# A change to a kernel

A Trainium2 kernel in raw Bass. Each change is traced through the code before it is run; then its result is given, and at the end why.

## The inputs

From the reference program:

~~~python
kernel_name = 'mk_gnn_ffn_d2_gnn_r32_84ba40'
~~~

The reference program's inputs, by name, type and shape:

~~~text
x: float32 [3125, 256]
src: int32 [50000]
dst: int32 [50000]
edge_attr_3: float32 [50000, 3]
edge_weight: float32 [50000]
L0_gnn_weight: float32 [256, 256]
L0_gnn_learnable_diag: float32 [256]
L0_gnn_bias: float32 [256]
L0_ffn_gate_w: float32 [256, 16]
L0_ffn_gate_b: float32 [16]
L0_ffn_w1: float32 [16, 256, 512]
L0_ffn_b1: float32 [16, 512]
L0_ffn_w2: float32 [16, 512, 256]
L0_ffn_b2: float32 [16, 256]
L0_ffn_gamma: float32 [256]
L0_ffn_beta: float32 [256]
L1_gnn_W: float32 [256, 256]
L1_gnn_a_src: float32 [8, 32]
L1_gnn_a_dst: float32 [8, 32]
L1_gnn_edge_W: float32 [256, 3]
L1_gnn_edge_b: float32 [256]
L1_gnn_bias: float32 [256]
L1_ffn_W1: float32 [256, 1024]
L1_ffn_b1: float32 [1024]
L1_ffn_Wg: float32 [1024, 8]
L1_ffn_bg: float32 [8]
L1_ffn_Wd: float32 [8, 1024, 256]
L1_ffn_bd: float32 [8, 256]
~~~

## The kernel

This version passes the check below. Parts that the changes do not touch are left out, as marked.

~~~python
import concourse.bass as bass
from concourse import mybir
from concourse.alu_op_type import AluOpType as ALU
from contextlib import ExitStack, contextmanager
F32 = mybir.dt.float32
I32 = mybir.dt.int32
BF16 = mybir.dt.bfloat16
ACT = mybir.ActivationFunctionType
AX = mybir.AxisListType.X
P = 128
N = 3125
C = 256
KC = C // P
NT = (N + P - 1) // P
NPAD = NT * P
E = 50000
EP, EJ = 125, 400
# ... lines 18 to 24 left out
H, D = 8, 32
E0, F0 = 16, 512
E1, F1 = 8, 1024
FC0, FC1 = F0 // P, F1 // P
S0 = (2 * NPAD + E0 * (P - 1)) // P
S1 = (NPAD + E1 * (P - 1)) // P
# ... lines 31 to 33 left out
BG = 4
# ... lines 35 to 41 left out
        self.eng, self.sem, self.base, self.n = eng, sem, 0, 0
# ... lines 43 to 46 left out
    def turn(self, i, per):
        self.start, self.per = (self.base + self.n if not hasattr(self, "start") else self.start), per
        self.base, self.n = self.start + i * per, 0
# ... lines 50 to 53 left out
class Pool_:
    def __init__(self, nc, ctx, tag):
        self.nc, self.ctx, self.tag = nc, ctx, tag
    def sb(self, name, shape, dt=F32):
        return self.ctx.enter_context(self.nc.sbuf_tensor(f"{self.tag}_{name}", shape, dt))
    def ps(self, name, shape, dt=F32):
        return self.ctx.enter_context(self.nc.psum_tensor(f"{self.tag}_{name}", shape, dt))
    def sem(self, name):
        sem = self.nc.alloc_semaphore(f"{self.tag}_{name}")
        self.ctx.callback(spent.append, sem)
        return sem
# ... lines 65 to 69 left out
def bc(ap, at, n):
    shape = list(ap.shape)
    ap = ap.unsqueeze(at)
    return ap.broadcast_to(shape[:at] + [n] + shape[at:])
# ... lines 74 to 86 left out
        def _(pool):
            nc.gpsimd.iota(cst["iota"][:], pattern=[[1, P]], base=0, channel_multiplier=0,
                           allow_small_or_imprecise_dtypes=True).then_inc(s_pool, 1)
            nc.gpsimd.iota(ip[:], pattern=[[0, 1]], base=0, channel_multiplier=1,
                           allow_small_or_imprecise_dtypes=True).then_inc(s_pool, 1)
        @block.vector
        def _(dve):
            link = Chain(dve, s_chain)
            dve.wait_ge(s_pool, 2)
            link(nc.vector.tensor_scalar(cst["lower"][:], cst["iota"][:], ip[:, 0:1], None, ALU.is_gt))
            link(nc.vector.tensor_scalar(cst["ident"][:], cst["iota"][:], ip[:, 0:1], None, ALU.is_equal))
            link(nc.vector.tensor_copy(cst["identb"][:], cst["ident"][:]))
            link(nc.vector.memset(cst["ones"][:], 1.0))
# ... lines 100 to 113 left out
    ends, base, cmp, at, start = (w[m] for m in ("ends", "base", "cmp", "at", "start"))
# ... lines 115 to 129 left out
    count, before = a.sb("count", [P, 2, K]), a.sb("before", [P, K])
    src, dst, nxt = (a.sb(m, [P, EJ], I32) for m in ("src", "dst", "nxt"))
    ew, attr, part, down = a.sb("ew", [P, EJ]), a.sb("attr", [P, EJ, 3]), a.sb("part", [P, EJ], I32), a.sb("down", [P, EJ])
# ... lines 133 to 135 left out
    wide = [a.sb(f"wide{k}", [P, 2, P]) for k in range(3)]
# ... lines 137 to 143 left out
    turned, pos_ps, row_ps = a.ps("turned", [P, 512]), a.ps("pos", [P, 512]), [a.ps(f"row{k}", [P, 512]) for k in range(2)]
    s_chain, s_count, s_sums, s_fill, s_tail, s_rec = (a.sem(m) for m in ("chain", "count", "sums", "fill", "tail", "rec"))
    s_edge, s_over, s_act, s_std, s_wide, s_row, s_seen = (
        a.sem(m) for m in ("edge", "over", "act", "std", "wide", "row", "seen"))
    s_wn, s_bias, s_turned, s_enc, s_zero, s_split, s_out = (
        a.sem(m) for m in ("wn", "bias", "turned", "enc", "zero", "split", "out"))
    s_src, s_dst, s_in, s_next, s_falls, s_fell, s_clear, s_keys, s_of, s_pos, s_none = (
        a.sem(m) for m in ("src", "dst", "in", "next", "falls", "fell", "clear", "keys", "of", "pos", "none"))
# ... lines 152 to 266 left out
                last = nc.tensor.transpose(turned[0:3, o * P:(o + 1) * P], wn[:, o, :], cst["ident"][:])
# ... lines 268 to 273 left out
                last = nc.tensor.matmul(pos_ps[:EP, 0:EJ], cst["ident"][:EP, 0:EP], seen[:EP, k, :],
                                        start=(k == 0), stop=(k == K - 1))
# ... lines 276 to 321 left out
    part, digit, pos = a.sb("part", [P, EJ], I32), a.sb("digit", [P, EJ]), a.sb("pos", [P, EJ], I32)
    before, count, total, base = (a.sb(m, [P, NT]) for m in ("before", "count", "total", "base"))
# ... lines 324 to 327 left out
    s_chain, s_count, s_sums, s_back, s_begin = (a.sem(m) for m in ("chain", "count", "sums", "back", "begin"))
# ... lines 329 to 370 left out
        def _(pe):
            with guarded(pe, only_if):
                for d, (shift, K) in enumerate(digits):
                    pe.wait_ge(s_count, d + 1)
                    nc.tensor.matmul(below_ps[:, 0:K], cst["lower"][:EP, :], count[:EP, 0:K], start=True, stop=True)
                    nc.tensor.matmul(total_ps[:, 0:K], cst["ones"][:EP, :], count[:EP, 0:K], start=True, stop=True).then_inc(s_sums, 1)
# ... lines 377 to 391 left out
        def _(sp):
            with guarded(sp, only_if):
                for d in range(len(digits)):
                    for s in range(2):
                        sp.wait_ge(s_free[s], (d + 1) * turns * 16 * B)
                    if d + 1 < len(digits):
                        sp.dma_start(rec[:EP], table[0:E].rearrange("(p j) r -> p j r", p=EP)).then_inc(s_back, 16)
                        sp.wait_ge(s_back, 16 * (d + 1))
def message_rows(nc, a, A, cst, n, tab1, starts, buckets, gbs, dump, mtab, etab, segtab, ix1, penn, wts, s_w1, s_wts,
                 x, mean, scale, agg):
    H8 = H
    RO, RL, ES, SR = 4, 7, 8, 3 * BG
    RS, late, AHEAD = RO + RL, E0 // 2, 3
# ... lines 405 to 424 left out
     s_line, s_seg, s_back, s_isend, s_cnt, s_penn, s_clear, s_lines) = (a.sem(m) for m in (
         "chain", "ix", "hot", "turned", "hott", "eth", "mm", "rw", "id", "go", "fields", "rcb", "rct", "place", "prep",
         "line", "seg", "back", "isend", "cnt", "penn", "clear", "lines"))
    s_shift, s_n, s_agg, s_here, s_sum, s_took, s_bias = (
        a.sem(m) for m in ("shift", "n", "agg", "here", "sum", "took", "bias"))
    s_rows = [a.sem(f"rows{s}") for s in range(RS)]
    s_tile, s_free = [a.sem(f"tile{s}") for s in range(8)], [a.sem(f"free{s}") for s in range(RS)]
    s_store, s_segst = [a.sem(f"store{s}") for s in range(ES)], [a.sem(f"segst{s}") for s in range(2)]
    rows = sorted1[:].rearrange("p g (q r) -> p g q r", r=8)
# ... lines 434 to 436 left out
        at = groups(t)
# ... lines 438 to 570 left out
                V.tensor_tensor(x[:, i, :], x[:, i, :], wts["bi"][:], ALU.add).then_inc(s_bias, 1)
# ... lines 572 to 750 left out
TURNS = NT // TB
HW = H * (D + 1)
HR = C + H
HN = C + H
HP = C + 2 * H
# ... lines 756 to 761 left out
    row_broadcast(sp, wts["bi"][:], A["L0_gnn_bias"], sem)
# ... lines 763 to 777 left out
    def stats(self, link, V, i, row):
        link(V.bn_stats(self.st[:, i, :], row))
    def variance(self, link, V, c):
        at = self.of(c)
# ... lines 782 to 790 left out
        at = self.of(c)
# ... lines 792 to 794 left out
        at = self.of(c)
        dve.wait_ge(self.s_std, c + 1)
        link(V.reciprocal(self.t0[:, at], self.t0[:, at]))
    def apply(self, V, i, to, row):
        return V.tensor_scalar(to, row, self.mean[:, i:i + 1], self.t0[:, i:i + 1], ALU.subtract, ALU.mult)
def nodes0(nc, a, cst, wts, s_wts, x, n, agg, ntab, logits):
    two = range(2)
    xs, xt = [a.sb(f"xs{s}", [P, C]) for s in two], [a.sb(f"xt{s}", [P, C]) for s in two]
    nn, xg = [a.sb(f"nn{s}", [P, TB, C]) for s in two], [a.sb(f"xg{s}", [P, C]) for s in two]
    p_t, p_o, p_g = ([a.ps(f"{m}{s}", [P, 512]) for s in two] for m in ("p_t", "p_o", "p_g"))
    p_l, p_b = a.ps("p_l", [P, 512]), a.ps("p_b", [P, 512])
    norm = Norm(a, "norm")
    s_chain, s_dg, s_xs, s_t, s_xt, s_o, s_up, s_n, s_g, s_xg, s_l, s_took, s_b, s_b1 = (a.sem(m) for m in (
        "chain", "dg", "xs", "t", "xt", "o", "up", "n", "g", "xg", "l", "took", "b", "b1"))
    s_store = [a.sem(f"store{s}") for s in two]
    AHEAD, BEHIND = 2, 8
    with nc.Block() as block:
        @block.sync
        def _(sp):
            for c in range(TURNS):
                sp.wait_ge(s_n, (c + 1) * TB)
                sp.dma_start(ntab[c * TB * P:(c + 1) * TB * P].rearrange("(t p) c -> p t c", p=P),
                             nn[c % 2][:]).then_inc(s_store[c % 2], 16)
            for k in two:
                sp.wait_ge(s_store[k], 16 * ((TURNS - k + 1) // 2))
        @block.vector
        def _(dve):
# ... lines 822 to 832 left out
            def normalized(c):
                norm.scale(dve, link, V, c)
                if c >= 2:
                    dve.wait_ge(s_store[c % 2], 16 * (c // 2))
                    dve.wait_ge(s_g, (c - 1) * TB)
                for b in range(TB):
                    norm.apply(V, c * TB + b, nn[c % 2][:, b, :], x[:, c * TB + b, :]).then_inc(s_n, 1)
# ... lines 840 to 860 left out
        def _(pe):
            T = nc.tensor
            def turn(i):
                pe.wait_ge(s_xs, i + 1)
                if i >= 2:
                    pe.wait_ge(s_xt, i - 1)
                for k in range(KC):
                    last = T.transpose(p_t[i % 2][:, k * P:(k + 1) * P], xs[i % 2][:, k * P:(k + 1) * P], cst["ident"][:])
                last.then_inc(s_t, 1)
# ... lines 870 to 963 left out
            def _(act):
                act.wait_ge(s_arg, 1)
                to = top[1] if ranks == 2 else logits
                nc.scalar.activation(to[:], to[:], ACT.Exp).then_inc(s_exp, 1)
def route(nc, a, cst, keys, ranks, K, S, experts, gather_at, scatter_at, first_load=None):
    J = ranks * NT
# ... lines 970 to 972 left out
    before, count, groups, ends, base = (a.sb(m, [P, K]) for m in ("before", "count", "groups", "ends", "base"))
    ti, posf, posi, part = a.sb("ti", [P, K], I32), a.sb("posf", [P, J]), a.sb("posi", [P, J], I32), a.sb("part", [P, J], I32)
# ... lines 975 to 980 left out
    at, late = a.sb("at", [P, S]), a.sb("late", [P, S])
    below_ps, total_ps, p_code = a.ps("below", [P, 512]), a.ps("total", [P, 512]), a.ps("p_code", [P, 512])
    s_pool, s_chain, s_count, s_sums, s_hot, s_code = (a.sem(m) for m in ("pool", "chain", "count", "sums", "hot", "code"))
    with nc.Block() as block:
        @block.gpsimd
        def _(pool):
            nc.gpsimd.iota(column[:], pattern=[[1, J]], base=0, channel_multiplier=0,
                           allow_small_or_imprecise_dtypes=True).then_inc(s_pool, 1)
            nc.gpsimd.iota(spare[:], pattern=[[P, S]], base=ranks * NPAD, channel_multiplier=1,
                           allow_small_or_imprecise_dtypes=True).then_inc(s_pool, 1)
        @block.sync
        def _(sp):
            if first_load is not None:
                first_load(sp)
        @block.vector
        def _(dve):
# ... lines 997 to 1021 left out
            for i in range(PARTS):
# ... lines 1023 to 1028 left out
                V.tensor_tensor(hot[i % 2][:], bc(cst["iota"][:], 1, JP), bc(lane[:, js], 2, P), ALU.is_equal).then_inc(s_hot, 1)
# ... lines 1030 to 1043 left out
        def _(pe):
            pe.wait_ge(s_count, 1)
            nc.tensor.matmul(below_ps[:, 0:K], cst["lower"][:], count[:], start=True, stop=True)
            nc.tensor.matmul(total_ps[:, 0:K], cst["ones"][:], count[:], start=True, stop=True).then_inc(s_sums, 1)
            for i in range(PARTS):
                pe.wait_ge(s_hot, i + 1)
                for j in range(JP):
                    last = nc.tensor.matmul(p_code[:, 0:3 * S], hot[i % 2][:, j, :], code[i % 2][:, j].rearrange("p k s -> p (k s)"),
# ... lines 1052 to 1059 stand in the diff
    xt, ht = [a.sb(f"xt{s}", [P, C]) for s in two], [a.sb(f"ht{s}", [P, FC, P]) for s in two]
    turned, y = [a.ps(f"turned{s}", [P, 512]) for s in two], [a.ps(f"y{s}", [P, 512]) for s in two]
    hidden = [a.ps(f"hidden{s}", [P, HB * 512]) for s in two]
# ... lines 1063 to 1076 stand in the diff
            def gather(t):
                if t >= RS:
                    pool.wait_ge(s_turned, t - RS + 1)
                    pool.sem_inc(s_go, 1)
# ... lines 1081 to 1113 stand in the diff
            for s in slots:
                pool.wait_ge(s_out[s], 16 * ((tiles - s + RS - 1) // RS))
        @block.vector
        def _(dve):
            V = nc.vector
            def expert(t):
                return dve.value_load(experts[0:1, t:t + 1], min_val=0, max_val=count - 1)
            def first_weights(t, e):
                if t:
                    dve.wait_ge(s_hidden, t)
                V.tensor_copy(own1[:], w1[:, bass.ds(e, 1)].rearrange("p a k f -> p (a k) f")).then_inc(s_own1, 1)
                if t >= 2:
                    dve.wait_ge(s_ht, t - 1)
                V.tensor_copy(bias[t % 2][:], b1t[:, bass.ds(e, 1), :].rearrange("p a f -> p (a f)")).then_inc(s_bias, 1)
            def second_weights(t, e):
                if t:
                    dve.wait_ge(s_y, t)
                V.tensor_copy(own2[:], w2[:, bass.ds(e, 1)].rearrange("p a f c -> p (a f) c")).then_inc(s_own2, 1)
            def emit(t, e):
                dve.wait_ge(s_y, t + 1)
# ... lines 1134 to 1170 stand in the diff
            def turn(t):
                pe.wait_ge(s_rows[t % RS], 16 * (t // RS + 1))
                if t >= 2:
                    pe.wait_ge(s_xt, t - 1)
                for k in range(KC):
                    last = T.transpose(turned[t % 2][:, k * P:(k + 1) * P], rows[t % RS][:, k * P:(k + 1) * P], cst["ident"][:])
# ... lines 1177 to 1184 stand in the diff
                    for k in range(KC):
                        last = T.matmul(hidden[t % 2][:, f * P:(f + 1) * P], own1[:, k, f * P:(f + 1) * P],
                                        xt[t % 2][:, k * P:(k + 1) * P], start=(k == 0), stop=(k == KC - 1))
                last.then_inc(s_hidden, 1)
            def second_products(t):
                pe.wait_ge(s_ht, t + 1)
                pe.wait_ge(s_own2, t + 1)
                if t >= 2:
                    pe.wait_ge(s_ys, t - 1)
                for f in range(FC):
                    last = T.matmul(y[t % 2][:, 0:C], ht[t % 2][:, f, :], own2[:, f, :], start=(f == 0), stop=(f == FC - 1))
                last.then_inc(s_y, 1)
            for sem, value in ready:
# ... lines 1198 to 1208 left out
        def _(act):
            S = nc.scalar
            def copy_rows(t):
                act.wait_ge(s_turned, t + 1)
                if t >= 2:
                    act.wait_ge(s_hidden, t - 1)
# ... lines 1215 to 1222 stand in the diff
                    last = S.activation(ht[t % 2][:, f, :], hidden[t % 2][:, f * P:(f + 1) * P], func,
                                        bias=bias[t % 2][:, f:f + 1])
                last.then_inc(s_ht, 1)
            copy_rows(0)
            copy_rows(1)
            for t in range(tiles):
# ... lines 1229 to 1234 stand in the diff
    got.append([acc[:, c * TB:(c + 1) * TB, 0:C] for c in range(TURNS)])
    n2 = [a.sb(f"n2{s}", [P, TB, C]) for s in two]
    w, av, minus = a.sb("w", [P, KC, HP]), a.sb("av", [P, 2, C]), a.sb("minus", [P, P], BF16)
    tmp, none = a.sb("tmp", [P, KC, C]), a.sb("none", [P, HR])
    xt = [a.sb(f"xt{s}", [P, C]) for s in two]
    row = [a.sb(f"row{s}", [P, HP]) for s in range(4)]
    p_w = a.ps("p_w", [P, KC, C])
    p_t, p_o, p_less, p_left = ([a.ps(f"{m}{s}", [P, 512]) for s in range(k)] for m, k in (
        ("p_t", 2), ("p_o", 2), ("p_less", 2), ("p_left", 1)))
    norm, again = Norm(a, "norm"), Norm(a, "again")
# ... lines 1245 to 1248 left out
    s_got, s_out = [a.sem(f"got{c}") for c in range(TURNS)], [a.sem(f"out{s}") for s in range(4)]
    with nc.Block() as block:
        @block.sync
        def _(sp):
# ... lines 1253 to 1256 left out
            def store(i):
                sp.wait_ge(s_row, i + 1)
                sp.dma_start(hdram[i * P:(i + 1) * P], row[i % 4][:, H:HP]).then_inc(s_out[i % 4], 16)
# ... lines 1260 to 1268 left out
            for k in range(4):
                sp.wait_ge(s_out[k], 16 * ((NT - k + 3) // 4))
        @block.vector
        def _(dve):
# ... lines 1273 to 1297 left out
            V.tensor_scalar(minus[:], cst["ident"][:], -1.0, None, ALU.mult).then_inc(s_minus, 1)
# ... lines 1299 to 1313 left out
        def _(pe):
            T = nc.tensor
            def turn(i):
                pe.wait_ge(s_n, i + 1)
                if i >= 2:
                    pe.wait_ge(s_xt, i - 1)
                for k in range(KC):
                    last = T.transpose(p_t[i % 2][:, k * P:(k + 1) * P], n2[i // TB % 2][:, i % TB, k * P:(k + 1) * P],
                                       cst["ident"][:])
                last.then_inc(s_t, 1)
# ... lines 1324 to 1363 left out
        def _(act):
            S = nc.scalar
            def apply(i):
                c, b = i // TB, i % TB
                if b == 0:
                    act.wait_ge(s_shift, c + 1)
                    if c >= 2:
                        act.wait_ge(s_t, (c - 1) * TB)
                S.activation(n2[c % 2][:, b, :], x[:, i, :], ACT.Identity, bias=again.mean[:, i:i + 1],
                             scale=again.t0[:, i:i + 1]).then_inc(s_n, 1)
            def copy_turned(i):
                act.wait_ge(s_t, i + 1)
                if i >= 2:
                    act.wait_ge(s_o, i - 1)
                S.copy(xt[i % 2][:], p_t[i % 2][:, 0:C]).then_inc(s_xt, 1)
            def take(i):
                act.wait_ge(s_o, i + 1)
                if i >= 4:
                    act.wait_ge(s_out[i % 4], 16 * (i // 4))
                    act.wait_ge(s_left, i - 3)
                S.copy(row[i % 4][:], p_o[i % 2][:, 0:HP]).then_inc(s_row, 1)
                S.copy(hparts[:, i, 0, :], p_o[i % 2][:, 0:HN]).then_inc(s_first, 1)
            def second(i):
                act.wait_ge(s_less, i + 1)
                S.copy(hparts[:, i, 1, :], p_less[i % 2][:, 0:HN]).then_inc(s_second, 1)
            def third(i):
                act.wait_ge(s_left, i + 1)
                S.copy(hparts[:, i, 2, :], p_left[0][:, 0:HN]).then_inc(s_third, 1)
            def clear(i):
                S.copy(acc[:, i, :], none[:]).then_inc(s_clear, 1)
            act.wait_ge(s_pw, 1)
            S.copy(w[:, :, H:H + C], p_w[:]).then_inc(s_w, 1)
# ... lines 1396 to 1419 left out
def ffn0(nc, cst, A, wts, s_w1, x, ntab, logits, wt):
    ytab = nc.dram_tensor("ytab0", (2 * NPAD + S0 * P, C), F32, kind="Internal").ap()
    with ExitStack() as c1:
        b = Pool_(nc, c1, "ffn0x")
        w2, b2b = b.sb("w2", [P, E0, FC0, C]), b.sb("b2b", [P, E0, C])
        experts, gather_at, scatter_at = b.sb("experts", [1, S0], I32), b.sb("gat", [P, S0], I32), b.sb("sat", [P, S0], I32)
        s_w2 = b.sem("w2")
        def load(sp):
            for e in range(E0):
                sp.dma_start(w2[:, e], A["L0_ffn_w2"][e].rearrange("(k p) c -> p k c", p=P)).then_inc(s_w2, 16)
            row_broadcast(sp, b2b[:], A["L0_ffn_b2"], s_w2)
        with ExitStack() as c2:
            keys = Pool_(nc, c2, "ffn0k").sb("keys", [P, 2 * NT])
            gate(nc, "gate0", cst, logits, E0, keys, [w[:] for w in wt])
            route(nc, Pool_(nc, c2, "route0"), cst, keys, 2, E0, S0, experts[:], gather_at[:], scatter_at[:], load)
        with ExitStack() as c2:
# ... lines 1436 to 1475 stand in the diff
        return len(tiles(c)) * P
    with nc.Block() as block:
        @block.sync
        def _(sp):
            row_broadcast(sp, bi[:], A["L1_gnn_bias"], s_bi)
            sp.dma_start(flat[:], A["L1_ffn_b1"].rearrange("(f p) -> f p", p=P)).then_inc(s_in, 16)
            sp.dma_start(w1[:], A["L1_ffn_W1"].rearrange("(k p) f -> p k f", p=P)).then_inc(s_in, 16)
            sp.dma_start(wg[:], A["L1_ffn_Wg"].rearrange("(k p) e -> p k e", p=P)).then_inc(s_in, 16)
            row_broadcast(sp, bg[:], A["L1_ffn_bg"], s_in)
# ... lines 1485 to 1521 stand in the diff
        @block.tensor
        def _(pe):
            T = nc.tensor
            def turn(i):
                pe.wait_ge(s_n, i + 1)
# ... lines 1527 to 1533 stand in the diff
                pe.wait_ge(s_xt, tiles(c)[-1] + 1)
                if j >= HS:
                    pe.wait_ge(s_ht, j - HS + 1)
                for k in range(KC):
# ... lines 1538 to 1543 stand in the diff
                if f == 0 and c:
                    pe.wait_ge(s_flip, c)
                T.matmul(p_g[0:E1, 0:wide(c)], wg[:, f, :], ht[j % 2][:, 0:wide(c)], start=(f == 0),
                         stop=(f == FC1 - 1)).then_inc(s_g, 1)
            def back(c):
                pe.wait_ge(s_flip, c + 1)
# ... lines 1550 to 1554 left out
            T.transpose(p_l[:, 0:FC1], flat[:], cst["ident"][0:FC1, 0:FC1]).then_inc(s_b1, 1)
            for i in tiles(0):
                turn(i)
            for j in range(CTURNS * FC1):
                c, f = j // FC1, j % FC1
                hidden(j)
# ... lines 1561 to 1569 stand in the diff
        def _(act):
            S = nc.scalar
            def copy_turned(i):
                c, b = i // CT, i % CT
# ... lines 1574 to 1593 stand in the diff
            for i in tiles(0):
                copy_turned(i)
            for j in range(CTURNS * FC1):
                c, f = j // FC1, j % FC1
# ... lines 1598 to 1604 stand in the diff
            flips(CTURNS - 1)
def split(link, V, parts, rest, src):
    link(V.tensor_copy(parts[0], src))
    link(V.tensor_tensor(rest, src, parts[0], ALU.subtract))
    link(V.tensor_copy(parts[1], rest))
    link(V.tensor_tensor(rest, rest, parts[1], ALU.subtract))
    link(V.tensor_copy(parts[2], rest))
def attention(nc, a, cst, etab, segtab, ewz, ix1, penn, gb, keep, hparts, hdram, acc, spare):
    RS, SE, TS = 12, 10, 4
    two = range(2)
# ... lines 1615 to 1620 left out
    rows = a.sb("rows", [P, RS, G, HR])
    enc = [a.sb(f"enc{s}", [P, G, C]) for s in two]
    al = [a.sb(f"al{s}", [P, BC, H]) for s in two]
    run, back = a.sb("run", [P, P]), a.sb("back", [P, P], BF16)
# ... lines 1625 to 1630 left out
    p_h = a.ps("p_h", [P, G, C])
# ... lines 1632 to 1636 left out
    (s_z, s_enc, s_h, s_prod, s_red, s_adst, s_al, s_line, s_chain, s_rb, s_back, s_backc, s_top, s_new, s_fall, s_edge,
     s_dif, s_ex, s_msg, s_wide, s_acc, s_add, s_go, s_weight, s_kept) = (a.sem(m) for m in (
         "z", "enc", "h", "prod", "red", "adst", "al", "line", "chain", "rb", "back", "backc", "top", "new", "fall", "edge",
         "dif", "ex", "msg", "wide", "acc", "add", "go", "weight", "kept"))
    s_rows, s_hz, s_seg = ([a.sem(f"{m}{s}") for s in range(k)] for m, k in (("rows", RS), ("hz", SE), ("seg", 2)))
# ... lines 1642 to 1647 left out
    with nc.Block() as block:
# ... lines 1649 to 1662 left out
        def _(pool):
            for g in range(NUG):
                if g >= RS:
                    pool.wait_ge(s_msg, g - RS + 1)
                for q in range(G):
                    nc.gpsimd.indirect_dma_start(
                        rows[:, g % RS, q, :], None, hdram,
                        bass.IndirectOffsetOnAxis(ap=ix1[:, g, q:q + 1], axis=0)).then_inc(s_rows[g % RS], 16)
        @block.tensor
        def _(pe):
# ... lines 1673 to 1728 left out
            def sums(g):
# ... lines 1730 to 1820 left out
        def _(dve):
# ... lines 1822 to 1826 left out
            def products(g):
                t, j, e = g // BG, g % BG, enc[g % 2]
                dve.wait_ge(s_h, g + 1)
                dve.wait_ge(s_enc, g + 1)
                V.tensor_tensor(e[:], e[:], p_h[:], ALU.mult).then_inc(s_prod, 1)
                dve.wait_ge(s_prod, g + 1)
                V.tensor_reduce(al[t % 2][:, j * G:(j + 1) * G, :].rearrange("p q h -> p (q h)"),
                                e[:].rearrange("p q (h d) -> p (q h) d", h=H), AX, ALU.add).then_inc(s_red, 1)
# ... lines 1835 to 1916 left out
def build(nc, A, out):
    spent.clear()
    with ExitStack() as ctx:
        top = Pool_(nc, ctx, "top")
        cst = {n: top.sb(n, [P, P]) for n in ("iota", "lower", "ident", "ones")}
# ... lines 1922 to 1930 left out
        ntab = nc.dram_tensor("ntab", (NPAD, C), F32, kind="Internal").ap()
# ... lines 1932 to 1935 left out
        with ExitStack() as cx:
# ... lines 1937 to 1955 left out
            s_w1, s_wts = w.sem("w1"), w.sem("small")
            logits, wt = w.sb("logits", [P, NT, E0]), [w.sb(f"wt{r}", [P, NT]) for r in range(2)]
            with ExitStack() as ce:
                wts["w1"] = Pool_(nc, ce, "first").sb("w1", [P, E0, KC, F0])
# ... lines 1960 to 1974 left out
            acc = Pool_(nc, cx, "sum").sb("acc", [P, NT, HW])
            with ExitStack() as c0:
                hparts = Pool_(nc, c0, "heads").sb("parts", [P, NT, 3, HN], BF16)
                with ExitStack() as c1:
                    nodes1(nc, Pool_(nc, c1, "upd1"), cst, A, wts, s_wts, x, ntab, ytab, wt, hparts, hdram, acc)
                with ExitStack() as c1:
                    attention(nc, Pool_(nc, c1, "att"), cst, etab, segtab, ewz, ix1, penn, gb[1], buckets[1], hparts, hdram, acc,
# ... lines 1982 to 1994 stand in the diff
        'L1_ffn_W1', 'L1_ffn_b1', 'L1_ffn_Wg', 'L1_ffn_bg', 'L1_ffn_Wd', 'L1_ffn_bd']
_OUT = ((N, C), 'float32')
def kernel(**inputs):
    import numpy as np
    import concourse.bacc as bacc
    from concourse.bass_utils import run_bass_kernel_spmd
# ... lines 2001 to 2010 left out
~~~

## The check

Each version is built for the chip and then run in the instruction-level simulator with its race detector on. The run must end, and the outputs must be finite and agree with the reference within bounds. A version can fail by a data race, a semaphore race, a deadlock, NaN or inf, wrong values, a read of memory that it has not written, or a refusal by the build. The simulator fills memory that was never written with NaN and refuses most reads of bytes that still belong to an earlier tile. The race detector takes semaphore waits and drains, with what follows from them, as order. Queue order serves between TensorE's matmuls and transposes, except in the row-tile case below; on another engine it does not order a compute instruction's write after an earlier compute instruction's read, whatever the distance. It also counts as data races, when nothing orders them, two engines on one PSUM bank and 32-partition quadrant, reads included; two matmuls from different row tiles of one tiling mode into one bank and quadrant; and two Pool instructions in which different Q7 cores both read or both write the same 16 partitions, the cores being counted from each operand's start partition. A wait on an engine's compute instruction covers its earlier compute instructions. Most reads of SBUF or PSUM bytes last written under another tensor's name are refused, padding included.

## Change 1, to the kernel above

~~~diff
--- before.py
+++ after.py
@@ -1052,8 +1052,8 @@
                                             start=(i == 0 and j == 0), stop=(i == PARTS - 1 and j == JP - 1))
                 last.then_inc(s_code, 1)
 def run_experts(nc, a, cst, tiles, count, experts, gather_at, scatter_at, rows_table, w1, b1t, FC, w2, b2, func, ytable,
-                ready, old=None, s_old=None, extra=None):
-    RS, XS = 3, 5
+                ready, extra):
+    RS = 3
     two, slots = range(2), range(RS)
     HB = (FC * P + 511) // 512
     rows, ys = [a.sb(f"rows{s}", [P, C]) for s in slots], [a.sb(f"ys{s}", [P, C]) for s in slots]
@@ -1063,14 +1063,9 @@
     s_turned, s_xt, s_hidden, s_ht, s_y, s_ys, s_go, s_own1, s_bias, s_own2 = (
         a.sem(m) for m in ("turned", "xt", "hidden", "ht", "y", "ys", "go", "own1", "bias", "own2"))
     s_rows, s_out = ([a.sem(f"{m}{s}") for s in slots] for m in ("rows", "out"))
-    fixed = len(w1.shape) == 3
-    own1 = w1 if fixed else a.sb("own1", [P, KC, FC * P])
-    bias = [b1t[:, 0, :]] * 2 if fixed else [a.sb(f"bias{s}", [P, FC]) for s in two]
-    own2 = a.sb("own2", [P, FC, C])
+    own1, own2 = a.sb("own1", [P, KC, FC * P]), a.sb("own2", [P, FC, C])
+    bias = [a.sb(f"bias{s}", [P, FC]) for s in two]
     s_extra = a.sem("extra")
-    if old is not None:
-        xw, part = [a.sb(f"xw{s}", [P, C + 1]) for s in range(XS)], a.sb("part", [P, C])
-        s_xw, s_part = [a.sem(f"xw{s}") for s in range(XS)], a.sem("part")
     with nc.Block() as block:
         @block.gpsimd
         def _(pool):
@@ -1081,33 +1076,16 @@
                 nc.gpsimd.indirect_dma_start(
                     rows[t % RS][:], None, rows_table,
                     bass.IndirectOffsetOnAxis(ap=gather_at[:, t:t + 1], axis=0)).then_inc(s_rows[t % RS], 16)
-            def gather_old(t):
-                if t == 0:
-                    pool.wait_ge(s_old, 16)
-                if t >= XS:
-                    pool.wait_ge(s_ys, t - XS + 1)
-                nc.gpsimd.indirect_dma_start(
-                    xw[t % XS][:], None, old,
-                    bass.IndirectOffsetOnAxis(ap=gather_at[:, t:t + 1], axis=0)).then_inc(s_xw[t % XS], 16)
             def scatter(t):
                 pool.wait_ge(s_ys, t + 1)
                 pool.sem_inc(s_go, 1)
                 to = bass.IndirectOffsetOnAxis(ap=scatter_at[:, t:t + 1], axis=0)
-                if old is None:
-                    nc.gpsimd.indirect_dma_start(ytable, to, ys[t % RS][:], None).then_inc(s_out[t % RS], 16)
-                else:
-                    nc.gpsimd.indirect_dma_start(ytable, to, ys[t % RS][:], None, bounds_check=N - 1,
-                                                 oob_is_err=False).then_inc(s_out[t % RS], 16)
+                nc.gpsimd.indirect_dma_start(ytable, to, ys[t % RS][:], None).then_inc(s_out[t % RS], 16)
             for t in range(RS):
                 gather(t)
-            if old is not None:
-                for t in range(2):
-                    gather_old(t)
             for t in range(tiles):
                 if t + RS < tiles:
                     gather(t + RS)
-                if old is not None and t + 2 < tiles:
-                    gather_old(t + 2)
                 if t:
                     scatter(t - 1)
             scatter(tiles - 1)
@@ -1134,37 +1112,24 @@
                 if t >= RS:
                     dve.wait_ge(s_out[t % RS], 16 * (t // RS))
                 bias2 = b2[:, bass.ds(e, 1), :].rearrange("p a c -> p (a c)")
-                if old is None:
-                    V.tensor_tensor(ys[t % RS][:], y[t % 2][:, 0:C], bias2, ALU.add).then_inc(s_ys, 1)
-                else:
-                    if t:
-                        dve.wait_ge(s_ys, t)
-                    V.tensor_tensor(part[:], y[t % 2][:, 0:C], bias2, ALU.add).then_inc(s_part, 1)
-                    dve.wait_ge(s_part, t + 1)
-                    dve.wait_ge(s_xw[t % XS], 16 * (t // XS + 1))
-                    V.scalar_tensor_tensor(ys[t % RS][:], part[:], xw[t % XS][:, C:C + 1], xw[t % XS][:, 0:C], ALU.mult,
-                                           ALU.add).then_inc(s_ys, 1)
+                V.tensor_tensor(ys[t % RS][:], y[t % 2][:, 0:C], bias2, ALU.add).then_inc(s_ys, 1)
             for sem, value in ready:
                 dve.wait_ge(sem, value)
             e = [expert(0), expert(1)]
-            if not fixed:
-                first_weights(0, e[0])
+            first_weights(0, e[0])
             second_weights(0, e[0])
-            if not fixed:
-                first_weights(1, e[1])
+            first_weights(1, e[1])
             for t in range(tiles):
                 if t + 2 < tiles:
                     e.append(expert(t + 2))
-                    if not fixed:
-                        first_weights(t + 2, e[2])
+                    first_weights(t + 2, e[2])
                 if t + 1 < tiles:
                     second_weights(t + 1, e[1])
                 emit(t, e.pop(0))
-                if extra is not None and t < NT:
+                if t < NT:
                     to, add = extra
                     V.tensor_tensor(to[:, t, :], to[:, t, :], add, ALU.add).then_inc(s_extra, 1)
-            if extra is not None:
-                dve.wait_ge(s_extra, NT)
+            dve.wait_ge(s_extra, NT)
         @block.tensor
         def _(pe):
             T = nc.tensor
@@ -1177,8 +1142,7 @@
                 last.then_inc(s_turned, 1)
             def first_products(t):
                 pe.wait_ge(s_xt, t + 1)
-                if not fixed:
-                    pe.wait_ge(s_own1, t + 1)
+                pe.wait_ge(s_own1, t + 1)
                 if t >= 2:
                     pe.wait_ge(s_ht, t - 1)
                 for f in range(FC):
@@ -1215,8 +1179,7 @@
                 S.copy(xt[t % 2][:], turned[t % 2][:, 0:C]).then_inc(s_xt, 1)
             def units(t):
                 act.wait_ge(s_hidden, t + 1)
-                if not fixed:
-                    act.wait_ge(s_bias, t + 1)
+                act.wait_ge(s_bias, t + 1)
                 if t >= 2:
                     act.wait_ge(s_y, t - 1)
                 for f in range(FC):
@@ -1229,6 +1192,112 @@
                 units(t)
                 if t + 2 < tiles:
                     copy_rows(t + 2)
+def last_experts(nc, a, cst, tiles, experts, gather_at, scatter_at, table, w2, b2, out, s_w2, s_old):
+    RS, YS = 6, 3
+    two = range(2)
+    half = FC1 // 2
+    rows, ys = [a.sb(f"rows{s}", [P, HT]) for s in range(RS)], [a.sb(f"ys{s}", [P, C]) for s in range(YS)]
+    ht, own2, part = [a.sb(f"ht{s}", [P, FC1, P]) for s in two], [a.sb(f"own2{s}", [P, FC1, C]) for s in two], a.sb("part", [P, C])
+    turned, y = [a.ps(f"turned{s}", [P, FC1, P]) for s in two], [a.ps(f"y{s}", [P, 512]) for s in two]
+    s_turned, s_ht, s_y, s_ys, s_go, s_own2, s_part = (a.sem(m) for m in ("turned", "ht", "y", "ys", "go", "own2", "part"))
+    s_rows, s_out = ([a.sem(f"{m}{s}") for s in range(k)] for m, k in (("rows", RS), ("out", YS)))
+    with nc.Block() as block:
+        @block.gpsimd
+        def _(pool):
+            def gather(t):
+                if t >= RS:
+                    pool.wait_ge(s_ys, t - RS + 1)
+                    pool.sem_inc(s_go, 1)
+                nc.gpsimd.indirect_dma_start(
+                    rows[t % RS][:], None, table,
+                    bass.IndirectOffsetOnAxis(ap=gather_at[:, t:t + 1], axis=0)).then_inc(s_rows[t % RS], 16)
+            def scatter(t):
+                pool.wait_ge(s_ys, t + 1)
+                pool.sem_inc(s_go, 1)
+                nc.gpsimd.indirect_dma_start(
+                    out, bass.IndirectOffsetOnAxis(ap=scatter_at[:, t:t + 1], axis=0), ys[t % YS][:], None,
+                    bounds_check=N - 1, oob_is_err=False).then_inc(s_out[t % YS], 16)
+            pool.wait_ge(s_old, 16)
+            for t in range(RS - 1):
+                gather(t)
+            for t in range(tiles):
+                if t:
+                    scatter(t - 1)
+                if t + RS - 1 < tiles:
+                    gather(t + RS - 1)
+            scatter(tiles - 1)
+            for s in range(YS):
+                pool.wait_ge(s_out[s], 16 * ((tiles - s + YS - 1) // YS))
+        @block.vector
+        def _(dve):
+            V = nc.vector
+            def expert(t):
+                return dve.value_load(experts[0:1, t:t + 1], min_val=0, max_val=E1 - 1)
+            def second_weights(t, e):
+                if t >= 2:
+                    dve.wait_ge(s_y, t - 1)
+                V.tensor_copy(own2[t % 2][:], w2[:, bass.ds(e, 1)].rearrange("p a f c -> p (a f) c")).then_inc(s_own2, 1)
+            def emit(t, e):
+                bias2 = b2[:, bass.ds(e, 1), :].rearrange("p a c -> p (a c)")
+                row = rows[t % RS]
+                dve.wait_ge(s_y, t + 1)
+                if t:
+                    dve.wait_ge(s_ys, t)
+                V.tensor_tensor(part[:], y[t % 2][:, 0:C], bias2, ALU.add).then_inc(s_part, 1)
+                dve.wait_ge(s_part, t + 1)
+                dve.wait_ge(s_rows[t % RS], 16 * (t // RS + 1))
+                if t >= YS:
+                    dve.wait_ge(s_out[t % YS], 16 * (t // YS))
+                V.scalar_tensor_tensor(ys[t % YS][:], part[:], row[:, F1 + C:F1 + C + 1], row[:, F1:F1 + C], ALU.mult,
+                                       ALU.add).then_inc(s_ys, 1)
+            dve.wait_ge(s_w2, 16 * (E1 + 1))
+            e = [expert(0), expert(1)]
+            second_weights(0, e[0])
+            second_weights(1, e[1])
+            for t in range(tiles):
+                if t + 2 < tiles:
+                    e.append(expert(t + 2))
+                emit(t, e.pop(0))
+                if t + 2 < tiles:
+                    second_weights(t + 2, e[1])
+        @block.tensor
+        def _(pe):
+            T = nc.tensor
+            def turn(t):
+                pe.wait_ge(s_rows[t % RS], 16 * (t // RS + 1))
+                if t >= 2:
+                    pe.wait_ge(s_ht, 2 * (t - 1))
+                for f in range(FC1):
+                    last = T.transpose(turned[t % 2][:, f, :], rows[t % RS][:, f * P:(f + 1) * P], cst["ident"][:])
+                    if f % half == half - 1:
+                        last.then_inc(s_turned, 1)
+            def products(t):
+                pe.wait_ge(s_own2, t + 1)
+                if t >= 2:
+                    pe.wait_ge(s_ys, t - 1)
+                for f in range(FC1):
+                    if f % half == 0:
+                        pe.wait_ge(s_ht, 2 * t + f // half + 1)
+                    last = T.matmul(y[t % 2][:, 0:C], ht[t % 2][:, f, :], own2[t % 2][:, f, :], start=(f == 0),
+                                    stop=(f == FC1 - 1))
+                last.then_inc(s_y, 1)
+            turn(0)
+            for t in range(tiles):
+                if t + 1 < tiles:
+                    turn(t + 1)
+                products(t)
+        @block.scalar
+        def _(act):
+            S = nc.scalar
+            def copy_rows(t):
+                for k in two:
+                    act.wait_ge(s_turned, 2 * t + k + 1)
+                    if t >= 2 and k == 0:
+                        act.wait_ge(s_y, t - 1)
+                    at = slice(k * half, (k + 1) * half)
+                    S.copy(ht[t % 2][:, at, :], turned[t % 2][:, at, :]).then_inc(s_ht, 1)
+            for t in range(tiles):
+                copy_rows(t)
 def nodes1(nc, a, cst, A, wts, s_wts, x, n_table, ytable, wt, hparts, hdram, acc):
     two = range(2)
     got = [[a.sb(f"got{r}{c}", [P, TB, C])[:] for c in range(TURNS)] for r in two]
@@ -1436,40 +1505,43 @@
             run_experts(nc, Pool_(nc, c2, "exp0"), cst, S0, E0, experts, gather_at, scatter_at, ntab, wts["w1"][:], wts["b1t"],
                         FC0, w2, b2b, ACT.Relu, ytab, ((s_w1, 16 * E0), (s_w2, 16 * (E0 + 1))), extra=(x, wts["be"][:]))
     return ytab
-def ffn1(nc, cst, x, ntab, out, front):
-    wt, w1, w2, b1t, b2b, logits, s_w2, old = (front[m] for m in ("wt", "w1", "w2", "b1t", "b2b", "logits", "s_w2", "old"))
+def ffn1(nc, cst, out, front):
+    wt, w2, b2b, logits, s_w2, table = (front[m] for m in ("wt", "w2", "b2b", "logits", "s_w2", "table"))
     with ExitStack() as c1:
         k = Pool_(nc, c1, "ffn1k")
         keys = k.sb("keys", [P, NT])
         experts, gather_at, scatter_at = k.sb("experts", [1, S1], I32), k.sb("gat", [P, S1], I32), k.sb("sat", [P, S1], I32)
         s_old = k.sem("old")
         def keep_weights(sp):
-            sp.dma_start(old[:, C:C + 1].rearrange("(t p) c -> p t c", p=P), wt[:].unsqueeze(2),
+            sp.dma_start(table[:, F1 + C:F1 + C + 1].rearrange("(t p) c -> p t c", p=P), wt[:].unsqueeze(2),
                          allow_slow_non_contiguous=True).then_inc(s_old, 16)
         gate(nc, "gate1", cst, logits, E1, keys, [wt[:]])
         with ExitStack() as c2:
             route(nc, Pool_(nc, c2, "route1"), cst, keys, 1, E1, S1, experts[:], gather_at[:], scatter_at[:], keep_weights)
         with ExitStack() as c2:
-            run_experts(nc, Pool_(nc, c2, "exp1"), cst, S1, E1, experts, gather_at, scatter_at, ntab, w1[:], b1t,
-                        FC1, w2, b2b, ACT.Gelu, out, ((s_w2, 16 * (E1 + 1)),), old, s_old)
+            last_experts(nc, Pool_(nc, c2, "exp1"), cst, S1, experts, gather_at, scatter_at, table, w2, b2b, out, s_w2, s_old)
+HT = F1 + C + 4
 CT = 4
 CTURNS = (NT + CT - 1) // CT
-def hidden1(nc, a, cst, A, x, acc, n, ntab, front):
-    w1, w2, b1t, b2b, logits, s_w2, old = (front[m] for m in ("w1", "w2", "b1t", "b2b", "logits", "s_w2", "old"))
+def hidden1(nc, a, cst, A, x, acc, front):
+    w2, b2b, logits, s_w2, table = (front[m] for m in ("w2", "b2b", "logits", "s_w2", "table"))
     two = range(2)
-    HS = 4
+    HS, RS, half = 3, 3, FC1 // 2
+    w1, b1t = a.sb("w1", [P, KC, F1]), a.sb("b1t", [P, FC1])
+    n, hr = [a.sb(f"n{s}", [P, CT, C]) for s in two], [a.sb(f"hr{s}", [P, CT, half * P]) for s in range(RS)]
     den, part = a.sb("den", [P, NT, H]), [a.sb(f"part{s}", [P, C]) for s in two]
     flat, wg, bg = a.sb("flat", [FC1, P]), a.sb("wg", [P, FC1, E1]), a.sb("bg", [P, E1])
     bi = a.sb("bi", [P, C])
     xt, ht = [a.sb(f"xt{s}", [P, KC, CT * P]) for s in two], [a.sb(f"ht{s}", [P, CT * P]) for s in two]
     flip = [a.sb(f"flip{s}", [E1, CT * P]) for s in two]
-    p_t = [a.ps(f"p_t{s}", [P, 512]) for s in two]
-    p_h = [a.ps(f"p_h{s}", [P, 512]) for s in range(HS)]
+    p_t = a.ps("p_t", [P, 2, C])
+    p_h, p_r = ([a.ps(f"{m}{s}", [P, 512]) for s in range(k)] for m, k in (("p_h", HS), ("p_r", 2)))
     p_g, p_l = a.ps("p_g", [P, 512]), a.ps("p_l", [P, 512])
     norm = Norm(a, "norm", CT)
     s_chain, s_in, s_b1, s_bt, s_n, s_t, s_xt, s_h, s_ht, s_g, s_flip, s_l = (a.sem(m) for m in (
         "chain", "in", "b1", "bt", "n", "t", "xt", "h", "ht", "g", "flip", "l"))
-    s_store, s_bi = a.sem("store"), a.sem("bi")
+    s_store, s_bi, s_back, s_hr = (a.sem(m) for m in ("store", "bi", "back", "hr"))
+    s_kept = [a.sem(f"kept{s}") for s in range(RS)]
     def tiles(c):
         return range(c * CT, min(c * CT + CT, NT))
     def wide(c):
@@ -1485,37 +1557,68 @@
             for e in range(E1):
                 sp.dma_start(w2[:, e], A["L1_ffn_Wd"][e].rearrange("(k p) c -> p k c", p=P)).then_inc(s_w2, 16)
             row_broadcast(sp, b2b[:], A["L1_ffn_bd"], s_w2)
-            for c in range(CTURNS):
+            def store_x(c):
                 lo, hi = tiles(c)[0], tiles(c)[-1] + 1
                 sp.wait_ge(s_n, hi)
-                sp.dma_start(ntab[lo * P:hi * P].rearrange("(t p) c -> p t c", p=P), n[:, lo:hi, :]).then_inc(s_store, 16)
-                sp.dma_start(old[lo * P:hi * P, 0:C].rearrange("(t p) c -> p t c", p=P), x[:, lo:hi, :]).then_inc(s_store, 16)
-            sp.wait_ge(s_store, 32 * CTURNS)
+                sp.dma_start(table[lo * P:hi * P, F1:F1 + C].rearrange("(t p) c -> p t c", p=P),
+                             x[:, lo:hi, :]).then_inc(s_store, 16)
+            def store_units(m):
+                lo, hi, at = tiles(m // 2)[0], tiles(m // 2)[-1] + 1, m % 2 * half * P
+                sp.wait_ge(s_hr, (m + 1) * half)
+                sp.dma_start(table[lo * P:hi * P, at:at + half * P].rearrange("(t p) f -> p t f", p=P),
+                             hr[m % RS][:, 0:hi - lo, :]).then_inc(s_kept[m % RS], 16)
+            store_x(0)
+            store_x(1)
+            for c in range(CTURNS):
+                store_units(2 * c)
+                store_units(2 * c + 1)
+                if c + 2 < CTURNS:
+                    store_x(c + 2)
+            sp.wait_ge(s_store, 16 * CTURNS)
+            for k in range(RS):
+                sp.wait_ge(s_kept[k], 16 * ((2 * CTURNS - k + RS - 1) // RS))
         @block.vector
         def _(dve):
             link, V = Chain(dve, s_chain), nc.vector
             sums = acc[:].rearrange("p t (h d) -> p t h d", d=D + 1)
-            def nodes(c):
-                for i in tiles(c):
-                    to = part[i % 2]
-                    link(V.tensor_tensor(to[:].rearrange("p (h d) -> p h d", d=D), sums[:, i, :, 0:D],
-                                         bc(den[:, i, :], 2, D), ALU.mult))
-                    link(V.tensor_tensor(to[:], to[:], bi[:], ALU.add))
-                    link(V.tensor_tensor(x[:, i, :], x[:, i, :], to[:], ALU.add))
-                    norm.stats(link, V, i, x[:, i, :])
-                norm.variance(link, V, c)
+            def node(i):
+                to = part[i % 2]
+                link(V.tensor_tensor(to[:].rearrange("p (h d) -> p h d", d=D), sums[:, i, :, 0:D],
+                                     bc(den[:, i, :], 2, D), ALU.mult))
+                link(V.tensor_tensor(to[:], to[:], bi[:], ALU.add))
+                link(V.tensor_tensor(x[:, i, :], x[:, i, :], to[:], ALU.add))
+                norm.stats(link, V, i, x[:, i, :])
             def normalized(c):
                 norm.scale(dve, link, V, c)
-                for i in tiles(c):
-                    norm.apply(V, i, n[:, i, :], x[:, i, :]).then_inc(s_n, 1)
+                if c >= 2:
+                    dve.wait_ge(s_t, tiles(c - 2)[-1] + 1)
+                for b, i in enumerate(tiles(c)):
+                    norm.apply(V, i, n[c % 2][:, b, :], x[:, i, :]).then_inc(s_n, 1)
+            def units_back(j):
+                c, m, f = j // FC1, j // half, j % half
+                dve.wait_ge(s_back, j + 1)
+                if f == 0 and m >= RS:
+                    dve.wait_ge(s_kept[m % RS], 16 * (m // RS))
+                V.tensor_copy(hr[m % RS][:, 0:len(tiles(c)), f * P:(f + 1) * P],
+                              p_r[j % 2][:, 0:wide(c)].rearrange("p (t m) -> p t m", m=P)).then_inc(s_hr, 1)
             link(V.tensor_scalar(den[:], sums[:, :, :, D], 1e-10, None, ALU.max))
             link(V.reciprocal(den[:], den[:]))
             dve.wait_ge(s_bi, 16)
-            nodes(0)
-            for c in range(CTURNS):
-                if c + 1 < CTURNS:
-                    nodes(c + 1)
+            for c in two:
+                for i in tiles(c):
+                    node(i)
+                norm.variance(link, V, c)
                 normalized(c)
+            for j in range(CTURNS * FC1):
+                c, f = j // FC1, j % FC1
+                units_back(j)
+                if c + 2 < CTURNS:
+                    if f < len(tiles(c + 2)):
+                        node(tiles(c + 2)[f])
+                    if f == CT:
+                        norm.variance(link, V, c + 2)
+                    if f == CT + 2:
+                        normalized(c + 2)
             dve.wait_ge(s_in, 64)
             dve.wait_ge(s_l, CTURNS)
             link(V.tensor_tensor(logits[:], p_l[:, 0:NT * E1].rearrange("p (t e) -> p t e", e=E1), bc(bg[:], 1, NT), ALU.add))
@@ -1527,7 +1630,8 @@
                 if i >= 2:
                     pe.wait_ge(s_xt, i - 1)
                 for k in range(KC):
-                    last = T.transpose(p_t[i % 2][:, k * P:(k + 1) * P], n[:, i, k * P:(k + 1) * P], cst["ident"][:])
+                    last = T.transpose(p_t[:, i % 2, k * P:(k + 1) * P], n[i // CT % 2][:, i % CT, k * P:(k + 1) * P],
+                                       cst["ident"][:])
                 last.then_inc(s_t, 1)
             def hidden(j):
                 c, f = j // FC1, j % FC1
@@ -1538,6 +1642,14 @@
                     last = T.matmul(p_h[j % HS][:, 0:wide(c)], w1[:, k, f * P:(f + 1) * P], xt[c % 2][:, k, 0:wide(c)],
                                     start=(k == 0), stop=(k == KC - 1))
                 last.then_inc(s_h, 1)
+            def turn_units(j):
+                c = j // FC1
+                pe.wait_ge(s_ht, j + 1)
+                if j >= 2:
+                    pe.wait_ge(s_hr, j - 1)
+                for b in range(len(tiles(c))):
+                    last = T.transpose(p_r[j % 2][:, b * P:(b + 1) * P], ht[j % 2][:, b * P:(b + 1) * P], cst["ident"][:])
+                last.then_inc(s_back, 1)
             def gates(j):
                 c, f = j // FC1, j % FC1
                 pe.wait_ge(s_ht, j + 1)
@@ -1561,9 +1673,11 @@
                 if c + 1 < CTURNS and f >= 3 and f - 3 < len(tiles(c + 1)):
                     turn(tiles(c + 1)[f - 3])
                 if j:
+                    turn_units(j - 1)
                     gates(j - 1)
                 if c and f == 2:
                     back(c - 1)
+            turn_units(CTURNS * FC1 - 1)
             gates(CTURNS * FC1 - 1)
             back(CTURNS - 1)
         @block.scalar
@@ -1574,20 +1688,21 @@
                 act.wait_ge(s_t, i + 1)
                 if c >= 2 and b == 0:
                     act.wait_ge(s_h, (c - 1) * FC1)
-                S.copy(xt[c % 2][:, :, b * P:(b + 1) * P], p_t[i % 2][:, 0:C].rearrange("p (k m) -> p k m", k=KC)).then_inc(s_xt, 1)
+                S.copy(xt[c % 2][:, :, b * P:(b + 1) * P], p_t[:, i % 2, :].rearrange("p (k m) -> p k m", k=KC)).then_inc(s_xt, 1)
             def units(j):
                 c, f = j // FC1, j % FC1
                 act.wait_ge(s_h, j + 1)
                 if j >= 2:
+                    act.wait_ge(s_back, j - 1)
                     act.wait_ge(s_g, j - 1)
-                S.activation(ht[j % 2][:, 0:wide(c)], p_h[j % HS][:, 0:wide(c)], ACT.Gelu, bias=b1t[:, 0, f:f + 1]).then_inc(s_ht, 1)
+                S.activation(ht[j % 2][:, 0:wide(c)], p_h[j % HS][:, 0:wide(c)], ACT.Gelu, bias=b1t[:, f:f + 1]).then_inc(s_ht, 1)
             def flips(c):
                 act.wait_ge(s_g, (c + 1) * FC1)
                 if c >= 2:
                     act.wait_ge(s_l, c - 1)
                 S.copy(flip[c % 2][:, 0:wide(c)], p_g[0:E1, 0:wide(c)]).then_inc(s_flip, 1)
             act.wait_ge(s_b1, 1)
-            S.copy(b1t[:, 0, :], p_l[:, 0:FC1]).then_inc(s_bt, 1)
+            S.copy(b1t[:], p_l[:, 0:FC1]).then_inc(s_bt, 1)
             act.wait_ge(s_bt, 1)
             norm.root(act, S, 0)
             norm.root(act, S, 1)
@@ -1598,7 +1713,7 @@
                 units(j)
                 if c and f == 0:
                     flips(c - 1)
-                if f == 1 and c + 2 < CTURNS:
+                if f == CT + 2 and c + 2 < CTURNS:
                     norm.root(act, S, c + 2)
                 if c + 1 < CTURNS and f >= 3 and f - 3 < len(tiles(c + 1)):
                     copy_turned(tiles(c + 1)[f - 3])
@@ -1982,13 +2097,12 @@
                               [wts["wn"][:].rearrange("p k c -> p (k c)"), wts["gabe"][:].rearrange("p r c -> p (r c)")])
             reuse_semaphores(nc)
             f = Pool_(nc, cx, "ffn1")
-            front = dict(wt=f.sb("wt", [P, NT]), w1=f.sb("w1", [P, KC, F1]), w2=f.sb("w2", [P, E1, FC1, C]),
-                         b1t=f.sb("b1t", [P, 1, FC1]), b2b=f.sb("b2b", [P, E1, C]), logits=f.sb("logits", [P, NT, E1]),
-                         s_w2=f.sem("w2"), old=nc.dram_tensor("xwtab", (NPAD, C + 1), F32, kind="Internal").ap())
+            front = dict(wt=f.sb("wt", [P, NT]), w2=f.sb("w2", [P, E1, FC1, C]), b2b=f.sb("b2b", [P, E1, C]),
+                         logits=f.sb("logits", [P, NT, E1]), s_w2=f.sem("w2"),
+                         table=nc.dram_tensor("htab", (NPAD, HT), F32, kind="Internal").ap())
             with ExitStack() as c0:
-                n = Pool_(nc, c0, "nodes1").sb("n", [P, NT, C])
-                hidden1(nc, Pool_(nc, c0, "hid1"), cst, A, x, acc, n, ntab, front)
-            ffn1(nc, cst, x, ntab, out, front)
+                hidden1(nc, Pool_(nc, c0, "hid1"), cst, A, x, acc, front)
+            ffn1(nc, cst, out, front)
 _INS = ['x', 'src', 'dst', 'edge_attr_3', 'edge_weight', 'L0_gnn_weight', 'L0_gnn_learnable_diag', 'L0_gnn_bias',
         'L0_ffn_gate_w', 'L0_ffn_gate_b', 'L0_ffn_w1', 'L0_ffn_b1', 'L0_ffn_w2', 'L0_ffn_b2', 'L0_ffn_gamma',
         'L0_ffn_beta', 'L1_gnn_W', 'L1_gnn_a_src', 'L1_gnn_a_dst', 'L1_gnn_edge_W', 'L1_gnn_edge_b', 'L1_gnn_bias',
~~~

### Trace

1. Hunks in order.
- `run_experts`: drops `old`, `fixed`, `xw`, `part`, `s_xw`, `s_part`, `gather_old`; `extra` becomes mandatory.
- New `last_experts`: SBUF `rows` (6 × [P, HT]), `ys`, `ht`, `own2`, `part`; PSUM `turned` (2 × [P, 8, 128]), `y` (2); semaphores `s_turned`, `s_ht` (two per tile), `s_y`, `s_ys`, `s_own2`, `s_part`, `s_rows`, `s_out`.
- `ffn1`: the weight goes to `table[:, F1 + C]`; `HT = 1284`.
- `hidden1` allocations: `HS` 4→3, local `w1`, `b1t`, `n` (two slots), `hr` (three); `p_t` becomes one tensor [P, 2, C]; new `p_r`; `s_back`, `s_hr`, `s_kept`.
- Sync: `store_x`, `store_units` into `table`.
- Vector: `node`, `normalized` into `n[c % 2]`, `units_back`, interleaved loop.
- PE: `turn` writes `p_t[:, i % 2, ...]`; new `turn_units`.
- ACT: `copy_turned` reads `p_t[:, i % 2, :]`; `units` waits on `s_back`; `norm.root` moves to `f == CT + 2`.
- `build`: `htab` replaces `xwtab`; `n` leaves.

2. Constants: NT = 25, CT = 4, CTURNS = 7, FC1 = 8, half = 4, KC = 2, S1 = (3200 + 1016) // 128 = 32. PSUM banks in `hidden1`: before 2 + 4 + 1 + 1 = 8. After: `p_t` 2 × 256 × 4 B = 2048 B, one bank's worth; `p_h` 3; `p_r` 2; `p_g`, `p_l` 2; total 8. PSUM is exactly full with 16 KiB, so `p_t` has no second bank to spread into, and both halves `i % 2 = 0` and `1` share one bank.

3. Does anything keep PE's write of one half of `p_t` apart from ACT's read of the other? The lines:
- PE: `pe.wait_ge(s_n, i + 1)`, `if i >= 2: pe.wait_ge(s_xt, i - 1)`, then `T.transpose(p_t[:, i % 2, k * P:(k + 1) * P], ...)`, `last.then_inc(s_t, 1)`.
- ACT: `act.wait_ge(s_t, i + 1)`, then `S.copy(xt[...], p_t[:, i % 2, :]...).then_inc(s_xt, 1)`.

Prologue `for i in tiles(0): turn(i)`:
- turn(0): waits `s_n >= 1`, writes bytes 0–1023 of the bank, `s_t` = 1.
- copy_turned(0): waits `s_t >= 1`, reads bytes 0–1023, all 128 partitions.
- turn(1): waits `s_n >= 2` only, as `i >= 2` is false; writes bytes 1024–2047, all partitions.

`s_n` comes from DVE's `norm.apply` in `normalized(0)`, which depends on ACT only through `s_std` from `norm.root(act, S, 0)`, placed before any `copy_turned`. So no chain leads from copy_turned(0) to turn(1), and copy_turned(0) waits only for turn(0). The two are unordered.
- turn(2): waits `s_xt >= 1`, that is copy_turned(0); it writes half 0 while copy_turned(1) reads half 1, again unordered.
- turn(3): waits `s_xt >= 2`; copy_turned(2) is free to overlap.

The wait `i - 1` was enough with two tensors of [P, 512], each a bank. The Trainium skill, "PSUM — Partial Sum Buffer", states that two engines on one bank and quadrant collide even at disjoint columns, and that guarding must go by bank and not by address. The check counts this as a data race. It is present in the first four tiles of `hidden1`.

4. Is that point reached? `run_experts` for `ffn0` passed `old=None`, `extra=(x, ...)` and `wts["w1"]` of shape [P, E0, KC, F0], four dims, so `fixed` was false. The kept branches are exactly those, and the waits removed (`s_old`, `s_xw`, `s_part`) belonged to the `old` path. Layer 0 emits the same instructions.

5. SBUF space in `hidden1`. Gone: outer `n` 25,600 B. Added: `n` 2 × 4,096, `hr` 3 × 4 × 512 × 4 = 24,576; net +7,168 B; `w1` and `b1t` only move. Visible residents: `w2` 65,536, `acc` 25 × 264 × 4 = 26,400, `x` 25,600, `b2b` 8,192, `w1` 8,192, `xt` 8,192, `ht` 4,096, `flip` 4,096, about 190 KB with the new tiles and constants. Other tensors of `cx` (lines 1937–1955) are left out, so the total cannot be formed. In `last_experts`: `rows` 30,816, `ht` 8,192, `own2` 16,384, `ys` and `part` 4,096: 59,488 B; PSUM 2 × 2 + 2 = 6 banks, which fits.

6. Start of `hidden1` on DVE: c = 0: node(0..3), variance(0), normalized(0) waits `s_std >= 1`; ACT's root(0) follows `s_b1` from the PE transpose of `flat`, which needs no DVE result in the printed lines. c = 1 follows with root(1). The bodies of `variance` and `root` are left out. The printed lines show no cycle before step 3's pair.

7. Steady loop, deadlock? DVE at j = 8c + 4 runs variance(c + 2), at j = 8c + 6 normalized(c + 2) after units_back(j), which needs `s_back >= j + 1`, so turn_units(j), so units(j). ACT issues root(c + 2) just after units(8c + 6); it needs variance from DVE trip 8c + 4, which needs only units(8c + 4). PE's turn of group c + 1 at f = 3..6 needs normalized(c + 1), done at DVE trip 8(c − 1) + 6. normalized(2) waits `s_t >= 4`, met in the prologue; that wait frees `n[0]`. All waits point backwards.

8. `p_r` and `hr`. turn_units(j) waits `s_hr >= j - 1`, so units_back(j − 2) has read the same bank; the two `p_r` tensors are separate banks. units(j) waits `s_back >= j - 1` before overwriting `ht[j % 2]`. m runs 0..13; store_units(m) waits `s_hr >= 4(m + 1)`; m = 3 waits `s_kept[0] >= 16`, the store of m = 0. Final counts: k = 0: 16 // 3 = 5 (0, 3, 6, 9, 12); k = 1: 5; k = 2: 14 // 3 = 4 (2, 5, 8, 11). They agree. At c = 6 one tile: wide = 128, `hr[...][:, 0:1]` written and stored alike.

9. `last_experts` banks. `turned[t % 2]` spans two banks, f 0–3 and f 4–7; ACT reads half k after `s_turned >= 2t + k + 1` while PE writes the other bank. turn(2) waits `s_ht >= 2`, both copies of tile 0. gather(6) waits `s_ys >= 1`; emit(0) follows `s_y`, which follows `s_ht` and the transposes, so the slot is free. `own2[t % 2]` is rewritten after `s_y >= t - 1`. `part` is guarded by `s_ys >= t`. Final `s_out` counts for 32 tiles: 11, 11, 10, matching slots 0, 1, 2.

10. `table` columns: 0–1023 by `store_units`, 1024–1279 by `store_x`, 1280 by `keep_weights`; 1281–1283 are never written, yet the gather copies whole rows of 1284. No compute reads those columns of `rows`; the gather itself may be counted as a read of unwritten DRAM. That comes only in `ffn1`, after `hidden1`.

11. Weighing. The shared bank of `p_t` lacks an order on every schedule and is met at turn(1) against copy_turned(0), the first tiles of the first changed phase. The unwritten padding of step 10 is possible and later. A refusal for SBUF space would come earlier, but the growth is about 7 KiB and the printed lines do not show an overflow. The forecast is a data race, a PSUM bank conflict on `p_t` between TensorE and ScalarE.

Verdict before the run: it fails with a data race (chance of passing: 4 in 100).

### Result

The version failed with a data race.

~~~text
PsumBankConflict: PSUM bank conflict (core 0): Activation READ(hid1_p_t) and the earlier PE WRITE(hid1_p_t) both use PSUM bank 0, partitions 0-31, and nothing orders them: the earlier instruction is PE instruction #7644 and engine Activation is only synchronized with PE instructions through #7642.
Prior Instruction I-53990 :  PE Matmult out=[dt.float32@hid1_p_t_set+384:[[512, 128], [1, 128]]] in=[dt.float32@top_ident_set:[[128, 128], [1, 128]], dt.float32@hid1_n0_set+384:[[1024, 128], [1, 128]]] start_tensor_calc=True stop_tensor_calc=True is_transpose=True tile_size=(128, 128) tile_position=(0, 0)  update:S[hid1_t]++1
Current Instruction I-54774 : ACT TensorCopy wait:S[hid1_t]>=1 out=[dt.float32@hid1_xt0_set:[[1024, 128], [512, 2], [1, 128]]] in=[dt.float32@hid1_p_t_set:[[512, 128], [1, 256]]]  update:S[hid1_xt]++1
~~~

## Trying a fix

Step 3 found this fault: `hid1_p_t` at byte 0 read by `copy_turned(0)` after `S[hid1_t]>=1`, while turn 1's transposes write from element 384 of that bank. A repair can make each turn wait for the preceding copy; all eight banks are taken.

~~~diff
--- before.py
+++ after.py
@@ -1628,6 +1628,6 @@
             def turn(i):
                 pe.wait_ge(s_n, i + 1)
-                if i >= 2:
-                    pe.wait_ge(s_xt, i - 1)
+                if i:
+                    pe.wait_ge(s_xt, i)
                 for k in range(KC):
                     last = T.transpose(p_t[:, i % 2, k * P:(k + 1) * P], n[i // CT % 2][:, i % CT, k * P:(k + 1) * P],
~~~

`turn(i)` now follows `copy_turned(i - 1)`, and each copy already follows its turn, so the bank has one user at a time. In the steady loop that copy stands at least one ACT trip earlier and needs only earlier PE work, so no cycle forms. The other changed PSUM tensors use separate banks or full waits. The remaining risk is the gather of the unwritten columns 1281 to 1283 of `table`, which the first failure may have hidden. Chance of passing: 77 in 100.

The patched version produced NaN or inf.

~~~text
NonfiniteError: htab has 384 nan elements, 0.23364485981308408% of the runs that the gather moves
~~~

### A second try, on top of the first

The first fault is gone: the run got past `hidden1`'s bank conflict, and the second fault that step 10 had named now shows. The message counts 384 NaN elements of `htab` in one gather's runs, which is 128 rows times 3, and 3 of 1284 is 0.2336%, the printed share. `HT = F1 + C + 4` makes a row 1284 wide. `store_units` fills columns 0 to 1023, `store_x` 1024 to 1279 and `keep_weights` 1280, so 1281 to 1283 keep the NaN fill, and `gather` in `last_experts` moves whole rows. The change set this off with its padding; the old table was `C + 1` wide and had none. Every gathered column must be written. Nothing reads the three padding columns, so dropping them in `HT` mends both the table and `rows`, with no added write.

~~~diff
--- before.py
+++ after.py
@@ -1521,5 +1521,5 @@
         with ExitStack() as c2:
             last_experts(nc, Pool_(nc, c2, "exp1"), cst, S1, experts, gather_at, scatter_at, table, w2, b2b, out, s_w2, s_old)
-HT = F1 + C + 4
+HT = F1 + C + 1
 CT = 4
 CTURNS = (NT + CT - 1) // CT
~~~

With `HT` at 1281 the three stores cover every column of all 3200 rows, and `hidden1` and `keep_weights` finish them before the gathers. The last column read, `F1 + C`, is still inside the row, and `rows` shrinks by 72 bytes per partition. The odd row length is 4-byte aligned, as 257 was. What remains is a later fault in `last_experts`, whose waits traced sound. Chance of passing: 88 in 100.

The patched version passed the check.

The passing run confirms both patches together; it was not made on a chip. The first try's "turn 1's transposes write from element 384" is off: slot 1 starts at element 256, and 384 belongs to the reported transpose, k = 1.

The patch cures both faults. It gives up the overlap of `turn(i)` with `copy_turned(i - 1)`, which one shared bank cannot allow.

## Why change 1 failed

Two engines on one bank and quadrant need an order, even at disjoint columns: the Trainium skill, "PSUM — Partial Sum Buffer", states it. Before the change each slot was its own `[P, 512]` tensor, a whole bank, so a wait on trip `i - 2` was enough. On a chip overlapping accesses would do harm: that page reports `PSUM_COLLISION`, status 1004, and mostly wrong data for colliding readers.

The second rule is the check's: a gather that moves whole rows reads each column of them, so padding must be written or left out, though no compute instruction uses it.

The trace in hindsight. The forecast was right. Step 3 decided it, on the bank count of step 2.

The first run settles step 5: the build accepted the space, although that sum lacked left-out tensors. Steps 3, 6 and 7 rested partly on the left-out bodies of `variance` and `root`; the patched version keeps that schedule, but for the tighter `s_xt` wait in `turn`, and ran to the end.

Step 10 named the second fault and its columns, and step 11 rightly placed it later. Only the run after the first try settled that the check refuses it; a trace that finds two faults should carry both into the repair.

To carry over. When a change packs two double-buffer PSUM slots into one tensor to free a bank, compute the bytes per partition: if both slots share a 2 KiB bank on the same 32-partition quadrant, the old wait on trip `i - 2` no longer keeps TensorE's write apart from another engine's read of trip `i - 1`.
